# A change to a kernel

A Trainium2 kernel in raw Bass for eight cores. Each change is traced through the code before it is run; then its result is given, and at the end why.

## The inputs

From the reference program:

~~~python
kernel_name = 'mk_prb_d1_jaxref_2048_6486e7'
def setup_inputs(seed: int = 0):
    np.random.seed(seed)
    _w = jnp.asarray
    def _L0_attn_setup():
        import jax, jax.numpy as jnp
        import numpy as np
        D_MODEL = 2048
        NUM_HEADS = 16
        NUM_GROUPS = 4
        HEAD_DIM = D_MODEL // NUM_HEADS
        ROPE_THETA = 10000.0
        def apply_rope(x):
            B, S, H, Dh = x.shape
            inv_freq = 1.0 / ROPE_THETA ** (jnp.arange(0, Dh, 2, dtype=jnp.float32) / Dh)
            pos = jnp.arange(S, dtype=jnp.float32)
            ang = pos[:, None] * inv_freq[None, :]
            cos = jnp.cos(ang)[None, :, None, :]
            sin = jnp.sin(ang)[None, :, None, :]
            x1 = x[..., 0::2]
            x2 = x[..., 1::2]
            r1 = x1 * cos - x2 * sin
            r2 = x1 * sin + x2 * cos
            return jnp.stack([r1, r2], axis=-1).reshape(B, S, H, Dh)
        key = jax.random.key(seed)
        kx, kq, kk, kv, ko = jax.random.split(key, 5)
        B, S = (4, 4096)
        x = jax.random.normal(kx, (B, S, D_MODEL), dtype=jnp.float32)
        init = 0.02
        Wq = jax.random.normal(kq, (D_MODEL, D_MODEL), dtype=jnp.float32) * init
        Wk = jax.random.normal(kk, (D_MODEL, D_MODEL), dtype=jnp.float32) * init
        Wv = jax.random.normal(kv, (D_MODEL, D_MODEL), dtype=jnp.float32) * init
        Wo = jax.random.normal(ko, (D_MODEL, D_MODEL), dtype=jnp.float32) * init
        return {'x': x, 'Wq': Wq, 'Wk': Wk, 'Wv': Wv, 'Wo': Wo}
    _L0_attn_in = _L0_attn_setup()
    def _L0_ffn_setup():
        import jax, jax.numpy as jnp
        import numpy as np
        DIM = 2048
        HID = 5632
        ZERO_POINT = 128.0
        def _qlinear(x, wq, scale):
            W = (wq.astype(jnp.float32) - ZERO_POINT) * scale[:, None]
            return jnp.einsum('bsd,hd->bsh', x, W)
        key = jax.random.key(seed)
        ks = jax.random.split(key, 7)
        B, S = (4, 2048)
        sg = jax.random.uniform(ks[1], (HID,)) * (0.02 / np.sqrt(DIM)) + 0.0001
        su = jax.random.uniform(ks[3], (HID,)) * (0.02 / np.sqrt(DIM)) + 0.0001
        sd = jax.random.uniform(ks[5], (DIM,)) * (0.02 / np.sqrt(HID)) + 0.0001
        return {'x': jax.random.normal(ks[0], (B, S, DIM), dtype=jnp.float32), 'wq_gate': jax.random.randint(ks[2], (HID, DIM), 0, 256, dtype=jnp.int32), 's_gate': sg, 'wq_up': jax.random.randint(ks[4], (HID, DIM), 0, 256, dtype=jnp.int32), 's_up': su, 'wq_down': jax.random.randint(ks[6], (DIM, HID), 0, 256, dtype=jnp.int32), 's_down': sd}
    _L0_ffn_in = _L0_ffn_setup()
    _d = {
        "L0_attn_x": _L0_attn_in["x"],
        "L0_attn_Wq": _L0_attn_in["Wq"],
        "L0_attn_Wk": _L0_attn_in["Wk"],
        "L0_attn_Wv": _L0_attn_in["Wv"],
        "L0_attn_Wo": _L0_attn_in["Wo"],
        "L0_ffn_wq_gate": _L0_ffn_in["wq_gate"],
        "L0_ffn_s_gate": _L0_ffn_in["s_gate"],
        "L0_ffn_wq_up": _L0_ffn_in["wq_up"],
        "L0_ffn_s_up": _L0_ffn_in["s_up"],
        "L0_ffn_wq_down": _L0_ffn_in["wq_down"],
        "L0_ffn_s_down": _L0_ffn_in["s_down"],
    }
    _x0 = _d["L0_attn_x"]
    _d["L0_attn_x"] = jax.random.normal(jax.random.fold_in(jax.random.key(seed), 1), (2, 8192, 2048), dtype=_x0.dtype)
    del _x0
    return _d
~~~

## The kernel

This version passes the check below. Parts that the changes do not touch are left out, as marked.

~~~python
import numpy as np
import contextlib
import ml_dtypes
import concourse.bass as bass
import concourse.mybir as mybir
from concourse.bass_utils import run_bass_kernel_spmd
F32 = mybir.dt.float32
BF16 = mybir.dt.bfloat16
U8 = mybir.dt.uint8
AF = mybir.ActivationFunctionType
ALU = mybir.AluOpType
AX = mybir.AxisListType
D = 2048
HID = 5632
NH = 16
T = 2048
CH = 1024
NCH = 2
# ... lines 19 to 24 left out
KB = 1024
GP = (7, 7, 8)
GOFF = (0, 7, 14)
EARLY = 5
X1A, X2B, DAB, S1, SA, SB, S2 = range(7)
# ... lines 30 to 32 left out
        self.kind = kind
# ... lines 34 to 46 left out
        un = Unit(kind, c, len(units), n[kind], nj)
# ... lines 48 to 51 left out
        un.ld = loaded[queue]
# ... lines 53 to 73 left out
def build_program():
    nc = bass.Bass("TRN2", target_bir_lowering=False)
    dx = nc.dram_tensor("x", [T, D], F32, kind="ExternalInput").ap()
# ... lines 77 to 88 left out
    dy = nc.dram_tensor("y", [T, D], F32, kind="ExternalOutput").ap()
    scr = nc.dram_tensor("scr", [NCH, 8, 128, 2048], F32).ap()
    xnd = nc.dram_tensor("xnd", [CH, D], BF16).ap()
    BASE = 17408
    names = {}
    def at(name, shape, dt, o):
        k = names[name] = names.get(name, 0) + 1
        return nc.alloc_sbuf_tensor_at(f"{name}_{k}", shape, dt, offset=BASE + int(o))
    X7 = at("X7", [128, 7 * 4096], BF16, 0)
    R1, R2, R3 = 56 * KB, 88 * KB, 120 * KB
# ... lines 99 to 105 stand in the diff
    ACTP = [at("actp", [128, 3584], BF16, (R1 if j < 4 else R2) + 7 * KB * (j % 4)) for j in range(8)]
    ACT4 = at("actp", [128, 3584], BF16, 144 * KB)
    Vb = at("Vb", [128, 16384], BF16, R3)
    xb1 = [at("xb1", [128, 2048], F32, R3 + 8 * KB * k) for k in range(2)]
    xn1 = [at("xn1", [128, 2048], BF16, R3 + 16 * KB + 4 * KB * k) for k in range(2)]
    asum = at("asum", [128, 12288], BF16, R3)
    ASUM = {SB: 0, SA: 2048, DAB: 4096}
    ST = [at("st", [128, 2048], F32, R3 + 8 * KB * k) for k in range(2)]
    STW = [at("stw", [128, 512], F32, o) for o in (R1 + 28 * KB, 194 * KB, 196 * KB, R1 + 30 * KB, 198 * KB, 200 * KB)]
    RAW = [at("raw", [128, 4096], BF16, (152 + 8 * k) * KB) for k in range(2)]
    DF = [at("wdf", [128, 5120], BF16, (168 + 10 * k) * KB) for k in range(2)]
    SNAP = [at("snap", [128, 512], F32, (188 + 2 * k) * KB) for k in range(3)]
# ... lines 118 to 120 left out
    VT = [at("vt", [128, 576], BF16, 200 * KB + 1152 * k) for k in range(3)]
    OT = [at("outT", [128, 2048], BF16, (194 + 4 * k) * KB) for k in range(2)]
# ... lines 123 to 129 left out
    eye_b = ata("eye_b", [128, 128], BF16, 256)
# ... lines 131 to 133 left out
    sgT = ata("sgT", [128, 44], F32, 192)
    suT = ata("suT", [128, 44], F32, 192)
    sdT = ata("sdT", [128, 16], F32, 64)
    eps_t = ata("eps_t", [128, 1], F32, 16)
    bn6 = ata("bn6", [128, 96], F32, 384)
    mv2 = ata("mv2", [128, 8], F32, 32)
    stdt = ata("stdt", [128, 4], F32, 16)
# ... lines 141 to 143 left out
    eye_f = at("eye_f", [128, 128], F32, 194 * KB)
    scl_stage = at("scl_stage", [44, 384], F32, 195 * KB)
    assert BASE + m <= 229376 - 512, f"sbuf over budget: {BASE + m}"
    p0 = nc.alloc_psum_tensor("p0", [128, 512], F32)
    p1 = nc.alloc_psum_tensor("p1", [128, 512], F32)
    p2 = nc.alloc_psum_tensor("p2", [128, 512], F32)
    p3 = nc.alloc_psum_tensor("p3", [128, 512], F32)
    ps = nc.alloc_psum_tensor("ps", [128, 2048], F32)
    BA, BB, BC, BF = p0[:], p1[:], p2[:], p3[:]
    def sideb(k):
        return ps[:].bitcast(BF16)[:, k * 1024:(k + 1) * 1024]
    stx = contextlib.ExitStack()
    def sem(name):
        return stx.enter_context(nc.semaphore(name))
# ... lines 158 to 164 stand in the diff
    s_raw = [sem(f"s_raw{k}") for k in range(2)]
    s_r8 = [sem(f"s_r8{k}") for k in range(2)]
    s_do = [sem(f"s_do{k}") for k in range(6)]
    s_acc = [sem(f"s_acc{k}") for k in range(2)]
    s_scr = [sem(f"s_scr{k}") for k in range(2)]
# ... lines 170 to 175 stand in the diff
    v_agg = sem("v_agg")
    a_std = sem("a_std")
    v_rc = sem("v_rc")
    v_nmr = sem("v_nmr")
    a_xn = sem("a_xn")
    p_tr = sem("p_tr")
    a_xnt = sem("a_xnt")
    v_xnt = sem("v_xnt")
    v_xs = sem("v_xs")
    p_scl = sem("p_scl")
    a_scl = sem("a_scl")
    p_prod = sem("p_prod")
# ... lines 188 to 197 left out
    v_f = sem("v_f")
    p_tp = sem("p_tp")
    a_yt = sem("a_yt")
# ... lines 201 to 208 left out
    v_at = sem("v_at")
    DST = [Qb, Kb, Vb]
    DW = [dwq, dwk, dwv]
    UNITS = schedule()
    PER = len(UNITS) // NCH
    QKV = 24
# ... lines 215 to 220 stand in the diff
    AV_N = (1, 4, 4, 4, 4, 4, 4, 4, 3)
    AV_0 = (0, 1, 5, 9, 13, 17, 21, 25, 29)
    def staged(un, q):
# ... lines 224 to 241 left out
    def view(t, off, dims):
        row = t[:].ap[0][0]
        return bass.AP(t, off, [[row, 128]] + dims)
    def operand(un, name, j):
        if un.kind in ("qkv", "gate", "up"):
# ... lines 247 to 265 left out
    def qkv_dst(un, b, tb):
        ob = 2 * un.pr + b
        slot = PERM[ob] if un.mat == 0 else ob
# ... lines 269 to 279 stand in the diff
            if u >= 2:
                e.wait_ge(v_df, 2 * (u - 2) + 2)
                e.wait_ge(p_prod, 7 * (u - 2) + 2)
# ... lines 283 to 293 left out
        def turn_a(c, n):
            wait_scaled(e, c, n)
            b = batch(n)
            e.dma_start_transpose(view(Qb, b * 512, [[128, 4], [1, 128]]), AT[n % 4][:]).then_inc(s_at[n % 4], 16)
# ... lines 298 to 305 left out
        def load_last(un):
            k = un.op % 2
            e.wait_ge(s_acc[0], 16 * 8 * (un.c + 1))
            e.wait_ge(s_acc[1], 16 * 8 * (un.c + 1))
# ... lines 310 to 331 stand in the diff
            e.wait_ge(a_qe, 2 * last.i + 2)
            e.wait_ge(v_c, 5 * last.u + 5)
            for n in range(3):
                turn_v(c, n)
            for n in range(NBAT):
                if n == 30:
                    load_raw(UNITS[base + WO0])
                if n + 3 < NBAT:
                    turn_v(c, n + 3)
                turn_a(c, n)
            load_raw(UNITS[base + WO0 + 1])
            for k in range(8):
# ... lines 344 to 357 stand in the diff
        e.dma_start(eye_f[:], deye).then_inc(s_eye, 16)
        e.dma_start(scl_stage[0:44, 0:128], dsg).then_inc(s_scl, 16)
        e.dma_start(scl_stage[0:44, 128:256], dsu).then_inc(s_scl, 16)
        e.dma_start(scl_stage[0:16, 256:384], dsd).then_inc(s_scl, 16)
        e.dma_start(mkt[:], dmskt).then_inc(s_msk, 16)
        def load_row(i):
            if i >= 2:
                e.wait_ge(a_xn, 2 * (8 + i - 1))
            rows = CH + 128 * i
            e.dma_start(xb1[i % 2][:], dx[rows:rows + 128, :]).then_inc(s_x1[i % 2], 16)
        def store_row(i):
            e.wait_ge(a_xn, 2 * (8 + i + 1))
            e.dma_start(xnd[128 * i:128 * i + 128, :], xn1[i % 2][:]).then_inc(s_xn[i % 2], 16)
        def copy_rows(k):
            e.dma_start(dy[128 * k:128 * k + 128, :], dx[128 * k:128 * k + 128, :]).then_inc(s_yx, 16)
        def load_raw(un):
            u = un.u
            e.wait_ge(v_df, 2 * (u - 2) + 2)
            e.wait_ge(p_prod, 7 * (u - 2) + 2)
# ... lines 377 to 383 left out
        def add_partial(un):
# ... lines 385 to 392 left out
            e.dma_start(scr[un.c, un.op], ST[k][:], accum_op=ALU.add).then_inc(s_acc[k], 16)
        def add_out(un):
            if un.c == 0 and un.op == 0:
                e.wait_ge(s_yx, 16 * 16)
            for h in range(2):
                e.wait_ge(a_yt, 2 * un.i + h + 1)
                rows = dy[un.c * CH + h * 512:un.c * CH + (h + 1) * 512, :].rearrange("(j p) cc -> p j cc", p=128)
                e.dma_start(rows[:, :, un.op * 256:(un.op + 1) * 256],
                            YT[h][:].rearrange("p (j cc) -> p j cc", j=4), accum_op=ALU.add).then_inc(s_y[h], 16)
        copied = 0
        for c in range(NCH):
            base = c * PER
            if c == 0:
                e.wait_ge(a_xn, 2 * 8)
# ... lines 407 to 412 left out
            for k in range(EF0, PER):
                un = UNITS[base + k]
                if k == EF0:
                    load_raw(un)
                    load_raw(UNITS[base + k + 1])
                if k + 2 < PER and UNITS[base + k + 2].ct >= 0:
                    load_raw(UNITS[base + k + 2])
                if un.c == 0 and un.kind in ("gate", "up") and un.i >= EARLY and copied < 16:
                    copy_rows(copied)
                    copied += 1
                if un.kind == "fa":
# ... lines 424 to 430 stand in the diff
                e.wait_ge(a_qe, 2 * w.i + 1)
            elif w.kind == "wo":
                e.wait_ge(a_we, 2 * w.i + 1)
            elif w.kind == "gate":
                e.wait_ge(a_g, 4 * w.i + 1)
            elif w.kind == "up":
                e.wait_ge(v_a, 4 * w.i + 1)
            elif w.kind == "fa":
                e.wait_ge(a_f, 4 * w.i + 1)
            else:
                e.wait_ge(v_f, 4 * w.i + 1)
        def wait_c(w):
# ... lines 443 to 452 left out
            else:
                e.wait_ge(v_f, 4 * w.i + 2)
        def product(un, bank, weights, k, name, first):
            for j in range(un.nj):
                ins = e.matmul(bank, weights(un, k, j), operand(un, name, j),
                               start=(first and j == 0), stop=(j == un.nj - 1), skip_group_check=True)
            ins.then_inc(p_prod, 1)
        def last_pair_last(un, w):
# ... lines 461 to 473 left out
            e.wait_ge(v_as, 3 * (22 * un.c + GOFF[un.g] + GP[un.g]))
            for bank, weights, k, name in three:
                j = un.nj - 1
                e.matmul(bank, weights(un, k, j), operand(un, name, j), start=False, stop=True,
                         skip_group_check=True).then_inc(p_prod, 1)
        def scores(c, n):
# ... lines 480 to 487 left out
            bank = ps[:, (n % 4) * 512:(n % 4 + 1) * 512]
            for j in range(4):
                g = b * 4 + j
                ins = e.matmul(bank[:, j * 128:(j + 1) * 128], Kb[:, g * 128:(g + 1) * 128],
                               Qb[:, g * 128:(g + 1) * 128], start=True, stop=True, skip_group_check=True)
            ins.then_inc(p_sc, 1)
        def with_v(c, n):
# ... lines 495 to 502 left out
            for j in range(4):
                g = b * 4 + j
                o = (n % 2) * 1024 + j * 256
                ins = e.matmul(ps[:, o:o + 129], Qb[:, g * 128:(g + 1) * 128],
                               VT[n % 3][:, j * 144:j * 144 + 129], start=True, stop=True, skip_group_check=True)
            ins.then_inc(p_av, 1)
        def beside(un, m):
            n = scores_of(un, m)
            if n is not None:
                scores(un.c, n)
            n = av_of(un, m)
            if n is not None:
                with_v(un.c, n)
        def unit(un):
            u = un.u
            k = u - un.c * PER
# ... lines 519 to 532 stand in the diff
            else:
                if w is not None:
                    wait_b(w)
                if un.ct >= 0:
                    e.wait_ge(a_ct, un.ct + 1)
                else:
# ... lines 539 to 552 stand in the diff
                product(un, BA, diff, D1, DAB, True)
                beside(un, 3)
            e.wait_ge(a_sn, 3 * u + 1)
            e.wait_ge(v_df, 2 * u + 2)
            product(un, BB, diff, D5, X2B, False)
            beside(un, 4)
# ... lines 559 to 571 stand in the diff
            for h, tiles in ((0, (2, 1)), (1, (0, 3))):
                if un.op >= 2:
                    e.wait_ge(a_yt, 2 * (un.i - 2) + h + 1)
                bank = sideb(2 * (un.op % 2) + h)
                for j in range(4):
                    for b in range(2):
# ... lines 578 to 611 stand in the diff
            raw, df = RAW[u % 2], DF[u % 2]
            if un.ct >= 0:
                e.wait_ge(s_r8[u % 2], 16 * un.ld)
            else:
                e.wait_ge(s_raw[u % 2], 16 * un.ld)
            if u >= 2:
                e.wait_ge(p_prod, 7 * (u - 2) + 7)
            e.tensor_tensor(view(df, 0, [[n, 3], [1, n]]), view(raw, 0, [[n, 3], [1, n]]),
                            view(raw, 3 * n, [[0, 3], [1, n]]), ALU.subtract).then_inc(v_df, 1)
            e.tensor_tensor(view(df, 3 * n, [[n, 2], [1, n]]), view(raw, n, [[n, 2], [1, n]]),
                            view(raw, 0, [[0, 2], [1, n]]), ALU.subtract).then_inc(v_df, 1)
        def mask(c, n):
# ... lines 624 to 628 left out
            e.tensor_tensor(Qb[:, b * 512:(b + 1) * 512], EB[n % 4][:], mkt[:], ALU.min).then_inc(v_pm, 1)
        def inverse(c, n):
# ... lines 631 to 634 left out
            e.reciprocal(ri4[:, (n % 3) * 4:(n % 3) * 4 + 4],
                         view(ps, (n % 2) * 1024 + 128, [[256, 4]])).then_inc(v_ri, 1)
            if n % 2 == 1:
                if n >= 4:
                    e.wait_ge(s_at[n % 4], 16 * (8 * c + n // 4))
# ... lines 640 to 651 stand in the diff
                for k in range(3):
# ... lines 653 to 665 stand in the diff
                ins = e.bn_stats(bn6[:, 24 * sl + 6 * j:24 * sl + 6 * j + 6], buf[:, 512 * j:512 * (j + 1)])
            ins.then_inc(v_bn, 1)
            e.wait_ge(v_bn, n + 1)
            e.bn_aggr(mv2[:, 2 * sl:2 * sl + 2], bn6[:, 24 * sl:24 * sl + 24]).then_inc(v_agg, 1)
        def scale_of(n):
            sl = n % 4
            e.wait_ge(a_std, n + 1)
            e.reciprocal(rstd[:, sl:sl + 1], stdt[:, sl:sl + 1]).then_inc(v_rc, 1)
# ... lines 674 to 689 stand in the diff
            elif w.kind == "fz":
                e.wait_ge(v_f, 4 * w.i + 4)
            elif w.kind == "gate":
                e.wait_ge(a_g, 4 * w.i + 4)
            elif w.kind == "fa":
# ... lines 695 to 697 left out
        def beside(un, m):
            n = scores_of(un, m)
            if n is not None:
# ... lines 701 to 704 left out
        def unit(un):
            u, i = un.u, un.i
            k = u - un.c * PER
            s3, s4, s1 = SNAP
            w = UNITS[u - 1] if u > 0 else None
            if k == 16 and un.c == 0:
                e.wait_ge(s_xn[0], 16 * 4)
                e.wait_ge(s_xn[1], 16 * 4)
            if k == 8 and un.c > 0:
                e.wait_ge(s_y[0], 16 * 8 * un.c)
                e.wait_ge(s_y[1], 16 * 8 * un.c)
            if u + 1 < len(UNITS):
# ... lines 717 to 722 stand in the diff
            beside(un, 2)
            beside(un, 3)
            if un.c == 0 and k < 16 and k % 2 == 0:
                t = k // 2
                e.wait_ge(s_x1[t % 2], 16 * (t // 2 + 1))
                stats(8 + t, xb1[t % 2])
            if un.kind == "fz":
                e.wait_ge(s_scr[un.op % 2], 16 * (i // 2 + 1))
                ot, st = OT[un.op % 2], ST[un.op % 2]
                if un.op >= 2:
                    e.wait_ge(p_tp, 2 * (i - 1))
            e.wait_ge(p_prod, 7 * u + 4)
            e.wait_ge(v_c, 5 * u + 1)
            e.tensor_tensor(s3[:], s4[:], BB, ALU.subtract).then_inc(v_c, 1)
            h0, h1 = 2 * (GOFF[un.g] + un.j), 2 * (GOFF[un.g] + un.j) + 1
            o0, o1 = 2 * un.op, 2 * un.op + 1
            if un.kind == "up":
# ... lines 740 to 744 left out
                e.scalar_tensor_tensor(TMP[:, 0:512], BB, suT[:, h0:h0 + 1], G[:, 0:512],
                                       ALU.mult, ALU.mult).then_inc(v_a, 1)
# ... lines 747 to 752 stand in the diff
                wait_yf(w)
            e.tensor_tensor(s1[:], s4[:], BC, ALU.subtract).then_inc(v_c, 1)
            if un.kind == "up":
                e.scalar_tensor_tensor(TMP[:, 512:1024], BC, suT[:, h1:h1 + 1], G[:, 512:1024],
                                       ALU.mult, ALU.mult).then_inc(v_a, 1)
            if un.kind == "fz":
                e.scalar_tensor_tensor(ot[:, 512:1024], BC, sdT[:, o1:o1 + 1], st[:, 512:1024],
                                       ALU.mult, ALU.add).then_inc(v_f, 1)
            beside(un, 5)
            e.wait_ge(p_prod, 7 * u + 6)
            e.wait_ge(v_c, 5 * u + 2)
            if un.kind == "qkv":
                e.tensor_tensor(qkv_dst(un, 0, 0), by8(s3[:]), by8(BA), ALU.add).then_inc(v_c, 1)
            elif un.kind == "wo":
# ... lines 767 to 769 left out
                e.tensor_tensor(STW[p][:], s3[:], BA, ALU.add).then_inc(v_c, 1)
            else:
                e.tensor_tensor(s3[:], s3[:], BA, ALU.add).then_inc(v_c, 1)
# ... lines 773 to 776 left out
            if un.kind == "fz":
                e.wait_ge(v_c, 5 * u + 4)
                e.scalar_tensor_tensor(ot[:, 1024:1536], s3[:], sdT[:, o0:o0 + 1], st[:, 1024:1536],
                                       ALU.mult, ALU.add).then_inc(v_f, 1)
            beside(un, 6)
            e.wait_ge(p_prod, 7 * u + 7)
            e.wait_ge(v_c, 5 * u + 3)
            if un.kind == "qkv":
                e.tensor_tensor(qkv_dst(un, 1, 1), by8(s1[:]), by8(BF), ALU.add).then_inc(v_c, 1)
            elif un.kind == "wo":
# ... lines 787 to 789 left out
                e.tensor_tensor(STW[p][:], s1[:], BF, ALU.add).then_inc(v_c, 1)
            else:
                e.tensor_tensor(s1[:], s1[:], BF, ALU.add).then_inc(v_c, 1)
            if un.kind == "up":
                e.wait_ge(v_c, 5 * u + 5)
                e.scalar_tensor_tensor(act(un, X2B, un.j), s1[:], suT[:, h1:h1 + 1], G[:, 1536:2048],
# ... lines 796 to 798 left out
                tmp = view(TMP, 0, [[512, 2], [1, 512]])
                e.tensor_tensor(view(a, S1 * 512, [[512, 2], [1, 512]]), tmp,
                                view(a, X1A * 512, [[0, 2], [1, 512]]), ALU.add).then_inc(v_as, 1)
                e.tensor_tensor(view(a, SB * 512, [[512, 2], [1, 512]]), tmp,
                                view(a, X2B * 512, [[0, 2], [1, 512]]), ALU.add).then_inc(v_as, 1)
                e.tensor_tensor(act(un, DAB, un.j), act(un, X1A, un.j), act(un, X2B, un.j), ALU.subtract).then_inc(v_as, 1)
            if un.kind == "fz":
                e.wait_ge(v_c, 5 * u + 5)
# ... lines 807 to 850 stand in the diff
                    e.wait_ge(p_tp, 2 * 8 * un.c)
                for k in range(3):
                    ins = e.memset(view(VT[k], 128, [[144, 4], [1, 1]]), 1.0)
                ins.then_inc(v_one, 1)
            unit(un)
    def scalar_program(e):
        def center(un):
            u, n = un.u, un.nj * 128
            e.wait_ge(v_df, 2 * u + 2)
            blocks = view(RAW[u % 2], 0, [[3 * n, 2], [1, n]])
            e.activation(blocks, blocks, AF.Identity, bias=zp_t[:]).then_inc(a_ct, 1)
        def wait_ya(w):
            if w.kind == "up":
                e.wait_ge(v_a, 4 * w.i + 3)
            elif w.kind == "fz":
                e.wait_ge(v_f, 4 * w.i + 3)
# ... lines 867 to 879 left out
        def scaled(c, n):
# ... lines 881 to 884 left out
            for j in range(4):
                o = (n % 2) * 1024 + j * 256
                ins = e.activation(AT[n % 4][:, j * 128:(j + 1) * 128], ps[:, o:o + 128], AF.Copy,
                                   scale=ri4[:, (n % 3) * 4 + j:(n % 3) * 4 + j + 1])
            ins.then_inc(a_at, 1)
        def beside(un, m):
            n = scores_of(un, m)
            if n is not None:
                exponential(un.c, n)
            n = av_of(un, m)
            if n is not None and n % 2 == 0:
                scaled(un.c, n)
        def out_tiles(un):
            for h in range(2):
                e.wait_ge(p_tp, 2 * un.i + h + 1)
# ... lines 900 to 905 stand in the diff
            s3, s4, s1 = SNAP
            w = UNITS[u - 1] if u > 0 else None
            e.wait_ge(p_prod, 7 * u + 1)
            if w is not None:
                wait_ya(w)
            e.activation(s3[:], BB, AF.Copy).then_inc(a_sn, 1)
            beside(un, 1)
            e.wait_ge(p_prod, 7 * u + 2)
            if w is not None:
                e.wait_ge(v_c, 5 * w.u + 3)
            e.activation(s4[:], BC, AF.Copy).then_inc(a_sn, 1)
            beside(un, 2)
            e.wait_ge(p_prod, 7 * u + 3)
            if w is not None:
                e.wait_ge(v_c, 5 * w.u + 5)
            e.activation(BF, BA, AF.Copy).then_inc(a_sn, 1)
            beside(un, 3)
            if u + 1 < len(UNITS) and UNITS[u + 1].ct >= 0:
                center(UNITS[u + 1])
            if un.c == 0 and k < 16:
# ... lines 926 to 931 stand in the diff
            if k == 8 and un.c > 0:
                e.wait_ge(s_y[0], 16 * 8 * un.c)
                e.wait_ge(s_y[1], 16 * 8 * un.c)
            if un.kind == "qkv":
                e.wait_ge(v_c, 5 * u + 2)
                e.activation(qkv_dst(un, 0, 1), by8(BB), AF.Copy).then_inc(a_qe, 1)
                beside(un, 4)
                e.wait_ge(v_c, 5 * u + 3)
                e.activation(qkv_dst(un, 1, 0), by8(BC), AF.Copy).then_inc(a_qe, 1)
# ... lines 941 to 946 stand in the diff
                        e.wait_ge(s_at[p], 16 * 8 * (un.c + 1))
                p, n = staged(un, 0)
# ... lines 949 to 951 left out
                e.activation(STW[p][:], BB, AF.Copy).then_inc(a_we, 1)
# ... lines 953 to 956 left out
                e.activation(STW[p][:], BC, AF.Copy).then_inc(a_we, 1)
            if un.kind == "gate":
# ... lines 959 to 965 left out
                e.activation(G[:, 0:512], BB, AF.Silu, scale=sgT[:, h0:h0 + 1]).then_inc(a_g, 1)
                beside(un, 4)
                e.wait_ge(v_c, 5 * u + 3)
                e.activation(G[:, 512:1024], BC, AF.Silu, scale=sgT[:, h1:h1 + 1]).then_inc(a_g, 1)
                beside(un, 5)
                e.wait_ge(v_c, 5 * u + 4)
                e.activation(G[:, 1024:1536], s3[:], AF.Silu, scale=sgT[:, h0:h0 + 1]).then_inc(a_g, 1)
                beside(un, 6)
                e.wait_ge(v_c, 5 * u + 5)
                e.activation(G[:, 1536:2048], s1[:], AF.Silu, scale=sgT[:, h1:h1 + 1]).then_inc(a_g, 1)
# ... lines 976 to 981 left out
            if un.kind == "fa":
# ... lines 983 to 986 left out
                if un.c > 0 and un.g == 0 and un.op < 2:
                    e.wait_ge(v_f, 32 * un.c)
                e.wait_ge(v_c, 5 * u + 2)
                e.activation(st[:, 0:512], BB, AF.Copy, scale=sdT[:, o0:o0 + 1]).then_inc(a_f, 1)
                e.wait_ge(v_c, 5 * u + 3)
                e.activation(st[:, 512:1024], BC, AF.Copy, scale=sdT[:, o1:o1 + 1]).then_inc(a_f, 1)
                e.wait_ge(v_c, 5 * u + 4)
                e.activation(st[:, 1024:1536], s3[:], AF.Copy, scale=sdT[:, o0:o0 + 1]).then_inc(a_f, 1)
                e.wait_ge(v_c, 5 * u + 5)
                e.activation(st[:, 1536:2048], s1[:], AF.Copy, scale=sdT[:, o1:o1 + 1]).then_inc(a_f, 1)
        def root(n):
            sl = n % 4
            e.wait_ge(v_agg, n + 1)
            e.activation(stdt[:, sl:sl + 1], mv2[:, 2 * sl + 1:2 * sl + 2], AF.Sqrt, bias=eps_t[:]).then_inc(a_std, 1)
        def normalize(un):
            k = un.u
            t, sl = k // 2, (8 + k // 2) % 4
            if k % 2 == 0:
                root(8 + t)
            else:
                e.wait_ge(v_nmr, 8 + t + 1)
                if t >= 2:
                    e.wait_ge(s_xn[t % 2], 16 * (t // 2))
# ... lines 1010 to 1047 stand in the diff
        block_.gpsimd(gpsimd_program)
        block_.tensor(tensor_program)
        block_.vector(vector_program)
# ... lines 1051 to 1053 left out
def _prep_weights(Wq, Wk, Wv, Wo, wq_gate, wq_up, wq_down):
    def proj_tile(W):
        t = np.ascontiguousarray(W.T).reshape(16, 128, 8, 2, 128).transpose(2, 1, 3, 0, 4).reshape(8, 128, 4096)
        t = np.ascontiguousarray(t)
        return np.ascontiguousarray(
            t.view(np.uint8).reshape(8, 128, 4096, 4)[..., 2:4]).view(ml_dtypes.bfloat16).reshape(8, 128, 4096)
# ... lines 1060 to 1094 left out
~~~

## The check

Each version is built for the chip and then run in the instruction-level simulator with its race detector on. The run must end, and the outputs must be finite and agree with the reference within bounds. A version can fail by a data race, a semaphore race, a deadlock, NaN or inf, wrong values, a read of memory that it has not written, or a refusal by the build. The simulator fills memory that was never written with NaN and refuses most reads of bytes that still belong to an earlier tile.

## Change 1, to the kernel above

~~~diff
--- before.py
+++ after.py
@@ -99,7 +99,8 @@
     Kb = at("Kb", [128, 16384], BF16, R1)
     AT = [at("att", [128, 512], BF16, R1 + 28 * KB + 1024 * k) for k in range(4)]
     YT = [at("yt", [128, 1024], BF16, R1 + 28 * KB + 2048 * k) for k in range(2)]
-    xbuf = [at("xbuf", [128, 2048], F32, R1 + 8 * KB * k) for k in range(4)]
+    YL = [at("yl", [128, 512], BF16, 152 * KB + 1024 * b) for b in range(4)]
+    xbuf = [at("xbuf", [128, 2048], F32, (R1 if k < 4 else R3) + 8 * KB * (k % 4)) for k in range(8)]
     Qb = at("Qb", [128, 16384], BF16, R2)
     xn_b = [at("xn_b", [128, 2048], BF16, R2 + 4 * KB * k) for k in range(4)]
     TX = [at("TX", [128, 8192], BF16, o) for o in (R2 + 16 * KB, R3 + 16 * KB)]
@@ -158,7 +159,7 @@
     s_eye = sem("s_eye")
     s_scl = sem("s_scl")
     s_msk = sem("s_msk")
-    s_x = [sem(f"s_x{k}") for k in range(4)]
+    s_x = [sem(f"s_x{k}") for k in range(8)]
     s_x1 = [sem(f"s_x1{k}") for k in range(2)]
     s_xn = [sem(f"s_xn{k}") for k in range(2)]
     s_xt = sem("s_xt")
@@ -170,6 +171,7 @@
     s_vt = [sem(f"s_vt{k}") for k in range(3)]
     s_at = [sem(f"s_at{k}") for k in range(4)]
     s_yx = sem("s_yx")
+    s_yl = sem("s_yl")
     s_y = [sem(f"s_y{k}") for k in range(2)]
     v_const = sem("v_const")
     v_bn = sem("v_bn")
@@ -215,6 +217,7 @@
     EF0 = QKV
     WO0 = QKV + 2 * EARLY
     FZ0 = PER - 8
+    FA0 = QKV + 2 * GP[0] + 8
     TILES = (0, 4, 1, 5, 2, 6, 3, 7)
     SC_AT = (2, 4, 6, 7)
     AV_AT = {1: (6,), 3: (1, 3, 5), 4: (1, 3, 5, 6)}
@@ -269,11 +272,18 @@
         return DST[un.mat][:].rearrange("p (g s i) -> p g s i", s=NH, i=8)[:, tb * 64:(tb + 1) * 64, slot, :]
     def by8(ap):
         return ap.rearrange("p (g i) -> p g i", i=8)
+    def act_tiles(i):
+        return 2 * (i + 1) if i < 6 else 12 + i - 5
+    def dve_tiles(i):
+        return max(0, i - 5)
+    def turned(i, h):
+        col = TILES[i] % 4 * 128
+        if TILES[i] < 4:
+            return view(X7, X1A * 4096 + col, [[512, 8], [1, 128]]) if h == 0 else view(TX[0], 4096 + col, [[512, 8], [1, 128]])
+        return view(TX[0], col, [[512, 8], [1, 128]]) if h == 0 else view(X7, X2B * 4096 + col, [[512, 8], [1, 128]])
     def issue_x(e, k, half):
-        if k >= 4:
-            e.wait_ge(a_xn, 2 * (k - 3))
         rows = TILES[k] * 128 + 64 * half
-        e.dma_start(xbuf[k % 4][64 * half:64 * half + 64, :], dx[rows:rows + 64, :]).then_inc(s_x[k % 4], 16)
+        e.dma_start(xbuf[k][64 * half:64 * half + 64, :], dx[rows:rows + 64, :]).then_inc(s_x[k], 16)
     def sync_program(e):
         def load_raw(un):
             u = un.u
@@ -310,22 +320,15 @@
             if un.op >= 2:
                 e.wait_ge(v_f, 4 * (un.i - 1))
             e.dma_start(ST[k][:], scr[un.c, un.op]).then_inc(s_scr[k], 16)
-        def turn_rows():
-            e.wait_ge(p_prod, 7 * FZ0)
-            e.wait_ge(s_xn[0], 16 * 4)
-            e.wait_ge(s_xn[1], 16 * 4)
-            for t, o, r, q in ((X7, X1A * 4096, 0, 0), (TX[1], 0, 512, 0), (X7, X2B * 4096, 512, 1024),
-                               (TX[1], 4096, 0, 1024)):
-                e.dma_start_transpose(view(t, o, [[512, 8], [1, 512]]), xnd[r:r + 512, q:q + 1024]).then_inc(s_xt, 16)
+        def turn_rows(t, o, r, q):
+            e.dma_start_transpose(view(t, o, [[512, 8], [1, 512]]), xnd[r:r + 512, q:q + 1024]).then_inc(s_xt, 16)
         for c in range(NCH):
             base = c * PER
             if c == 0:
-                for k in range(4):
+                for k in range(8):
                     issue_x(e, k, 0)
                 load_raw(UNITS[0])
                 load_raw(UNITS[1])
-                for k in range(4, 8):
-                    issue_x(e, k, 0)
             for k in range(2 if c == 0 else 0, QKV):
                 load_raw(UNITS[base + k])
             last = UNITS[base + QKV - 1]
@@ -344,14 +347,23 @@
                 if k + 2 < 8:
                     load_raw(UNITS[base + WO0 + k + 2])
                 store_partial(UNITS[base + WO0 + k])
+            if c == 0:
+                e.wait_ge(p_prod, 7 * (FA0 + 8))
+                e.wait_ge(s_xn[0], 16 * 4)
+                e.wait_ge(s_xn[1], 16 * 4)
+                turn_rows(TX[1], 0, 512, 0)
+                turn_rows(TX[1], 4096, 0, 1024)
             load_last(UNITS[base + FZ0])
             load_last(UNITS[base + FZ0 + 1])
             if c == 0:
-                turn_rows()
+                e.wait_ge(p_prod, 7 * FZ0)
+                turn_rows(X7, X1A * 4096, 0, 0)
+                turn_rows(X7, X2B * 4096, 512, 1024)
             for k in range(2, 8):
                 load_last(UNITS[base + FZ0 + k])
         for k in range(2):
-            e.wait_ge(s_y[k], 16 * 8 * NCH)
+            e.wait_ge(s_y[k], 16 * (8 * NCH - 1))
+        e.wait_ge(s_yl, 16 * 4)
         e.wait_ge(s_yx, 16 * 16)
         e.nop()
     def gpsimd_program(e):
@@ -424,7 +436,14 @@
                     add_partial(un)
                 if un.kind == "fz" and un.op > 0:
                     add_out(UNITS[base + k - 1])
-            add_out(UNITS[base + PER - 1])
+            if c + 1 < NCH:
+                add_out(UNITS[base + PER - 1])
+        un = UNITS[-1]
+        for b, (o, h) in enumerate(((0, 1), (1, 0), (0, 0), (1, 1))):
+            e.wait_ge(a_yt, 2 * un.i + b + 1)
+            rows = dy[un.c * CH + h * 512:un.c * CH + (h + 1) * 512, :].rearrange("(j p) cc -> p j cc", p=128)
+            e.dma_start(rows[:, :, un.op * 256 + o * 128:un.op * 256 + (o + 1) * 128],
+                        YL[b][:].rearrange("p (j cc) -> p j cc", j=4), accum_op=ALU.add).then_inc(s_yl, 16)
     def tensor_program(e):
         def wait_b(w):
             if w.kind == "qkv":
@@ -519,14 +538,14 @@
             w = UNITS[u - 1] if u >= 1 else None
             if k == 0:
                 if un.c == 0:
-                    e.wait_ge(a_xnt, 8)
-                    e.wait_ge(v_xnt, 8)
+                    e.wait_ge(a_xnt, act_tiles(7))
+                    e.wait_ge(v_xnt, dve_tiles(7))
                 else:
                     e.wait_ge(s_xt, 16 * 4)
-                e.wait_ge(v_xs, 12 * (un.c + 1))
+                e.wait_ge(v_xs, 12 * un.c + 10)
             first = un.kind == "wo" and un.op == 0
             if first:
-                e.wait_ge(v_at, 10 * un.c + 6)
+                e.wait_ge(v_at, 10 * un.c + 4)
             if un.kind in ("fa", "fz") and un.op == 0:
                 e.wait_ge(v_as, 3 * (22 * un.c + GOFF[un.g] + GP[un.g] - 1))
                 last_pair_last(un, w)
@@ -539,14 +558,18 @@
                     e.wait_ge(s_raw[u % 2], 16 * un.ld)
                 product(un, BB, block, 0, SB, True)
                 beside(un, 1)
+                if k == 0:
+                    e.wait_ge(v_xs, 12 * un.c + 11)
                 if w is not None:
                     wait_c(w)
                 if first:
-                    e.wait_ge(v_at, 10 * un.c + 7)
+                    e.wait_ge(v_at, 10 * un.c + 5)
                 product(un, BC, block, 3, SA, True)
                 beside(un, 2)
                 if first:
-                    e.wait_ge(v_at, 10 * un.c + 10)
+                    e.wait_ge(v_at, 10 * un.c + 6)
+                if k == 0:
+                    e.wait_ge(v_xs, 12 * un.c + 12)
                 if w is not None:
                     e.wait_ge(v_c, 5 * w.u + 4)
                 e.wait_ge(v_df, 2 * u + 1)
@@ -559,13 +582,27 @@
             e.wait_ge(a_sn, 3 * u + 2)
             product(un, BC, diff, D2, X1A, False)
             beside(un, 5)
-            if un.kind == "fz" and un.op > 0:
-                transposes(UNITS[u - 1])
+            if w is not None and w.kind == "fz":
+                transposes(w)
+            if first:
+                e.wait_ge(v_at, 10 * un.c + 8)
             e.wait_ge(a_sn, 3 * u + 3)
             product(un, BA, diff, D7, S2, False)
             beside(un, 6)
+            if first:
+                e.wait_ge(v_at, 10 * un.c + 10)
+            if un is UNITS[-1]:
+                last_tiles(un, 0)
+                last_tiles(un, 1)
             product(un, BF, diff, D6, S1, False)
             beside(un, 7)
+        def last_tiles(un, b):
+            e.wait_ge(v_f, 4 * un.i + b + 1)
+            e.wait_ge(a_yt, 2 * un.i)
+            for j in range(4):
+                ins = e.transpose(sideb(b)[:, j * 128:(j + 1) * 128],
+                                  OT[un.op % 2][:, b * 512 + j * 128:b * 512 + (j + 1) * 128], eye_b[:])
+            ins.then_inc(p_tp, 1)
         def transposes(un):
             ot = OT[un.op % 2]
             e.wait_ge(v_f, 4 * un.i + 4)
@@ -578,34 +615,34 @@
                         o = tiles[b] * 512 + j * 128
                         ins = e.transpose(bank[:, j * 256 + b * 128:j * 256 + (b + 1) * 128], ot[:, o:o + 128], eye_b[:])
                 ins.then_inc(p_tp, 1)
-        e.wait_ge(s_eye, 16)
-        e.wait_ge(s_scl, 48)
-        e.transpose(BA[0:128, 0:44], scl_stage[0:44, 0:128], eye_f[0:44, 0:44]).then_inc(p_scl, 1)
-        e.transpose(BB[0:128, 0:44], scl_stage[0:44, 128:256], eye_f[0:44, 0:44]).then_inc(p_scl, 1)
-        e.transpose(BC[0:128, 0:16], scl_stage[0:16, 256:384], eye_f[0:16, 0:16]).then_inc(p_scl, 1)
-        e.wait_ge(v_const, 1)
+        def factors():
+            e.wait_ge(s_eye, 16)
+            e.wait_ge(s_scl, 48)
+            e.transpose(BA[0:128, 0:44], scl_stage[0:44, 0:128], eye_f[0:44, 0:44]).then_inc(p_scl, 1)
+            e.transpose(BB[0:128, 0:44], scl_stage[0:44, 128:256], eye_f[0:44, 0:44]).then_inc(p_scl, 1)
+            e.transpose(BC[0:128, 0:16], scl_stage[0:16, 256:384], eye_f[0:16, 0:16]).then_inc(p_scl, 1)
+        e.wait_ge(v_const, 4)
         for i in range(8):
+            if i == 3:
+                factors()
             for h in range(2):
                 g = 2 * i + h
                 pb = sideb(g % 4)
                 e.wait_ge(a_xn, g + 1)
                 if i >= 2:
-                    if h == 0:
-                        e.wait_ge(a_xnt, i - 1)
-                    else:
-                        e.wait_ge(v_xnt, i - 1)
+                    e.wait_ge(a_xnt, act_tiles(i - 2))
                 for j in range(8):
                     kc = h * 8 + j
                     ins = e.transpose(pb[:, j * 128:(j + 1) * 128],
                                       xn_b[i % 4][:, kc * 128:(kc + 1) * 128], eye_b[:])
                 ins.then_inc(p_tr, 1)
         e.wait_ge(a_scl, 3)
-        e.wait_ge(a_xnt, 8)
+        e.wait_ge(a_xnt, act_tiles(7))
         e.matmul(BF, eye_b[:], operand(UNITS[0], X1A, 0), start=True, stop=True, skip_group_check=True)
         for un in UNITS:
             unit(un)
-            if un.kind == "fz" and un.op == 7:
-                transposes(un)
+        last_tiles(UNITS[-1], 2)
+        last_tiles(UNITS[-1], 3)
     def vector_program(e):
         def diffs(un):
             u, n = un.u, un.nj * 128
@@ -640,12 +677,11 @@
                 e.wait_ge(v_ri, t + 1)
                 e.tensor_tensor(view(AT[n % 4], 0, [[128, 4], [1, 128]]), view(ps, (n % 2) * 1024, [[256, 4], [1, 128]]),
                                 view(ri4, (n % 3) * 4, [[1, 4], [0, 128]]), ALU.mult).then_inc(v_am, 1)
-        def attn_sums(c, q):
-            def part(name):
-                o = {X1A: 0, S2: 64, S1: 8192, X2B: 8192 + 64}[name] + 32 * q * 128
-                return view(Qb, o, [[8, 8], [128, 32], [1, 8]])
-            def dst(name):
-                return view(asum, 6144 * q + ASUM[name], [[256, 8], [8, 32], [1, 8]])
+        def part(name, q):
+            o = {X1A: 0, S2: 64, S1: 8192, X2B: 8192 + 64}[name] + 32 * q * 128
+            return view(Qb, o, [[8, 8], [128, 32], [1, 8]])
+        def attn_sum(c, q, name):
+            dst = view(asum, 6144 * q + ASUM[name], [[256, 8], [8, 32], [1, 8]])
             for k in range(4):
                 e.wait_ge(s_at[k], 16 * (8 * c + 4 * (q + 1)))
             if q == 0:
@@ -653,13 +689,18 @@
                     e.wait_ge(s_vt[k], 16 * (c * len(range(k, NBAT, 3)) + 8))
             else:
                 e.wait_ge(p_av, NBAT * (c + 1))
-            e.tensor_tensor(dst(SB), part(S1), part(X2B), ALU.add).then_inc(v_at, 1)
-            e.tensor_tensor(dst(SA), part(X1A), part(S2), ALU.add).then_inc(v_at, 1)
-            e.tensor_tensor(dst(DAB), part(X1A), part(X2B), ALU.subtract).then_inc(v_at, 1)
-            n = 10 * c + 5 * q
-            e.wait_ge(v_at, n + 2)
-            e.tensor_tensor(part(S2), part(S2), part(X2B), ALU.add).then_inc(v_at, 1)
-            e.tensor_tensor(part(S1), part(S1), part(X1A), ALU.add).then_inc(v_at, 1)
+            if name == SB:
+                e.tensor_tensor(dst, part(S1, q), part(X2B, q), ALU.add).then_inc(v_at, 1)
+            elif name == SA:
+                e.tensor_tensor(dst, part(X1A, q), part(S2, q), ALU.add).then_inc(v_at, 1)
+            else:
+                e.tensor_tensor(dst, part(X1A, q), part(X2B, q), ALU.subtract).then_inc(v_at, 1)
+        def attn_in_place(c):
+            e.wait_ge(v_at, 10 * c + 6)
+            for q in range(2):
+                e.tensor_tensor(part(S2, q), part(S2, q), part(X2B, q), ALU.add).then_inc(v_at, 1)
+            for q in range(2):
+                e.tensor_tensor(part(S1, q), part(S1, q), part(X1A, q), ALU.add).then_inc(v_at, 1)
         def stats(n, buf):
             sl = n % 4
             for j in range(4):
@@ -674,16 +715,19 @@
             e.wait_ge(v_rc, n + 1)
             e.tensor_scalar(nmr[:, sl:sl + 1], mv2[:, 2 * sl:2 * sl + 1], rstd[:, sl:sl + 1], -1.0,
                             ALU.mult, ALU.mult).then_inc(v_nmr, 1)
-        def sums(c, q):
+        def sums(c, q, n):
             col = q * 128
             tx = view(TX[c], col, [[4096, 2], [512, 8], [1, 128]])
-            e.tensor_tensor(view(X7, S1 * 4096 + col, [[4096, 2], [512, 8], [1, 128]]), tx,
-                            view(X7, X1A * 4096 + col, [[0, 2], [512, 8], [1, 128]]), ALU.add).then_inc(v_xs, 1)
-            e.tensor_tensor(view(X7, SB * 4096 + col, [[4096, 2], [512, 8], [1, 128]]), tx,
-                            view(X7, X2B * 4096 + col, [[0, 2], [512, 8], [1, 128]]), ALU.add).then_inc(v_xs, 1)
-            e.tensor_tensor(view(X7, DAB * 4096 + col, [[512, 8], [1, 128]]),
-                            view(X7, X1A * 4096 + col, [[512, 8], [1, 128]]),
-                            view(X7, X2B * 4096 + col, [[512, 8], [1, 128]]), ALU.subtract).then_inc(v_xs, 1)
+            if n == 0:
+                e.tensor_tensor(view(X7, SB * 4096 + col, [[4096, 2], [512, 8], [1, 128]]), tx,
+                                view(X7, X2B * 4096 + col, [[0, 2], [512, 8], [1, 128]]), ALU.add).then_inc(v_xs, 1)
+            elif n == 2:
+                e.tensor_tensor(view(X7, DAB * 4096 + col, [[512, 8], [1, 128]]),
+                                view(X7, X1A * 4096 + col, [[512, 8], [1, 128]]),
+                                view(X7, X2B * 4096 + col, [[512, 8], [1, 128]]), ALU.subtract).then_inc(v_xs, 1)
+            else:
+                e.tensor_tensor(view(X7, S1 * 4096 + col, [[4096, 2], [512, 8], [1, 128]]), tx,
+                                view(X7, X1A * 4096 + col, [[0, 2], [512, 8], [1, 128]]), ALU.add).then_inc(v_xs, 1)
         def wait_yf(w):
             if w.kind == "up":
                 e.wait_ge(v_a, 4 * w.i + 4)
@@ -717,6 +761,16 @@
                 diffs(UNITS[u + 1])
             if un.c == 0 and k < 16 and k % 2 == 1:
                 scale_of(8 + k // 2)
+            if k == EF0 + 6:
+                attn_sum(un.c, 0, SB)
+            if k == EF0 + 8:
+                attn_sum(un.c, 0, DAB)
+            if k == EF0 + 9:
+                attn_sum(un.c, 1, SB)
+                attn_sum(un.c, 1, SA)
+                attn_sum(un.c, 1, DAB)
+            if k == WO0:
+                attn_in_place(un.c)
             beside(un, 1)
             e.wait_ge(a_sn, 3 * u + 2)
             e.tensor_tensor(s4[:], s3[:], s4[:], ALU.add).then_inc(v_c, 1)
@@ -747,6 +801,8 @@
             if un.kind == "fz":
                 e.scalar_tensor_tensor(ot[:, 0:512], BB, sdT[:, o0:o0 + 1], st[:, 0:512],
                                        ALU.mult, ALU.add).then_inc(v_f, 1)
+            if k == EF0 + 6:
+                attn_sum(un.c, 0, SA)
             beside(un, 4)
             e.wait_ge(p_prod, 7 * u + 5)
             if w is not None:
@@ -807,44 +863,51 @@
                 e.scalar_tensor_tensor(ot[:, 1536:2048], s1[:], sdT[:, o1:o1 + 1], st[:, 1536:2048],
                                        ALU.mult, ALU.add).then_inc(v_f, 1)
             beside(un, 7)
-            if k == EF0 + 5:
-                attn_sums(un.c, 0)
-            if k == EF0 + 8:
-                attn_sums(un.c, 1)
-            if un.kind == "fz" and un.c == 0 and 3 <= un.op <= 6:
-                if un.op == 3:
+            if un.kind == "fz" and un.c == 0 and 1 <= un.op <= 6:
+                if un.op == 1:
                     e.wait_ge(s_xt, 16 * 4)
-                sums(1, un.op - 3)
-        e.wait_ge(s_eye, 16)
-        e.tensor_copy(eye_b[:], eye_f[:]).then_inc(v_const, 1)
+                for n in (2 * un.op - 2, 2 * un.op - 1):
+                    sums(1, n // 3, n % 3)
         e.memset(eps_t[:], EPS).then_inc(v_const, 1)
         e.memset(shift_t[:], SHIFT).then_inc(v_const, 1)
         e.memset(zp_t[:], -128.0).then_inc(v_const, 1)
+        def tile_stats(i):
+            e.wait_ge(s_x[i], 32)
+            stats(i, xbuf[i])
         def evict_xnt(i):
-            pb = sideb((2 * i + 1) % 4)
             e.wait_ge(p_tr, 2 * i + 2)
-            col = TILES[i] % 4 * 128
-            if TILES[i] < 4:
-                dst = view(TX[0], 4096 + col, [[512, 8], [1, 128]])
-            else:
-                dst = view(X7, X2B * 4096 + col, [[512, 8], [1, 128]])
-            e.tensor_copy(dst, pb.rearrange("p (k t) -> p k t", t=128)).then_inc(v_xnt, 1)
-        for i in range(8):
-            e.wait_ge(s_x[i % 4], 32 * (i // 4 + 1))
-            stats(i, xbuf[i % 4])
-            scale_of(i)
-            if i >= 1:
-                evict_xnt(i - 1)
-            if i == 1:
-                diffs(UNITS[0])
-            if i >= 2 and i % 2 == 0:
-                e.wait_ge(a_xnt, i)
-                e.wait_ge(v_xnt, i)
-                sums(0, TILES[i - 1] % 4)
+            e.tensor_copy(turned(i, 1), sideb((2 * i + 1) % 4).rearrange("p (k t) -> p k t", t=128)).then_inc(v_xnt, 1)
+        def tile_sums(p):
+            e.wait_ge(a_xnt, act_tiles(2 * p + 1))
+            if dve_tiles(2 * p + 1) > 0:
+                e.wait_ge(v_xnt, dve_tiles(2 * p + 1))
+            for n in range(3):
+                sums(0, p, n)
+        tile_stats(0)
+        e.wait_ge(s_eye, 16)
+        e.tensor_copy(eye_b[:], eye_f[:]).then_inc(v_const, 1)
+        scale_of(0)
+        tile_stats(1)
+        tile_stats(2)
+        scale_of(1)
+        tile_stats(3)
+        scale_of(2)
+        tile_stats(4)
+        scale_of(3)
+        tile_stats(5)
+        scale_of(4)
+        tile_sums(0)
+        tile_stats(6)
+        scale_of(5)
+        tile_stats(7)
+        scale_of(6)
+        tile_sums(1)
+        scale_of(7)
+        diffs(UNITS[0])
+        tile_sums(2)
+        evict_xnt(6)
         evict_xnt(7)
-        e.wait_ge(a_xnt, 8)
-        e.wait_ge(v_xnt, 8)
-        sums(0, TILES[7] % 4)
+        tile_sums(3)
         for un in UNITS:
             if un.u - un.c * PER == EF0:
                 if un.c > 0:
@@ -900,6 +963,9 @@
                 if un.i > 0:
                     e.wait_ge(s_y[h], 16 * un.i)
                 e.activation(YT[h][:], sideb(2 * (un.op % 2) + h), AF.Copy).then_inc(a_yt, 1)
+        def last_tile(un, b):
+            e.wait_ge(p_tp, 2 * un.i + b + 1)
+            e.activation(YL[b][:], sideb(b)[:, 0:512], AF.Copy).then_inc(a_yt, 1)
         def unit(un):
             u, i = un.u, un.i
             k = u - un.c * PER
@@ -926,6 +992,9 @@
                 normalize(un)
             if un.kind == "fz" and un.op > 0:
                 out_tiles(UNITS[u - 1])
+            if un is UNITS[-1]:
+                for b in range(4):
+                    last_tile(un, b)
             if k == 16 and un.c == 0:
                 e.wait_ge(s_xn[0], 16 * 4)
                 e.wait_ge(s_xn[1], 16 * 4)
@@ -941,6 +1010,8 @@
                 beside(un, 5)
                 beside(un, 6)
                 beside(un, 7)
+                if w is not None and w.kind == "fz":
+                    out_tiles(w)
             if un.kind == "wo":
                 if un.op == 0:
                     for p in range(4):
@@ -1010,38 +1081,44 @@
                 for h in range(2):
                     e.activation(xn1[t % 2][:, h * 1024:(h + 1) * 1024], xb1[t % 2][:, h * 1024:(h + 1) * 1024],
                                  AF.Identity, bias=nmr[:, sl:sl + 1], scale=rstd[:, sl:sl + 1]).then_inc(a_xn, 1)
-        for i in range(4):
+        for i in range(8):
             issue_x(e, i, 1)
-        for k, (dst, w, bank) in enumerate(((sgT, 44, BA), (suT, 44, BB), (sdT, 16, BC))):
-            e.wait_ge(p_scl, k + 1)
-            e.activation(dst[:], bank[0:128, 0:w], AF.Copy).then_inc(a_scl, 1)
-        e.wait_ge(v_const, 4)
-        def evict_xnt(i):
-            e.wait_ge(p_tr, 2 * i + 1)
-            col = TILES[i] % 4 * 128
-            if TILES[i] < 4:
-                dst = view(X7, X1A * 4096 + col, [[512, 8], [1, 128]])
-            else:
-                dst = view(TX[0], col, [[512, 8], [1, 128]])
-            e.activation(dst, sideb((2 * i) % 4).rearrange("p (k t) -> p k t", t=128), AF.Copy).then_inc(a_xnt, 1)
-        for i in range(8):
+        e.wait_ge(v_const, 3)
+        e.activation(stdt[:, 3:4], eps_t[:], AF.Sqrt, bias=eps_t[:])
+        def tile_rows(i):
             sl = i % 4
-            root(i)
             e.wait_ge(v_nmr, i + 1)
             if i >= 4:
                 e.wait_ge(p_tr, 2 * (i - 3))
             for h in range(2):
-                e.activation(xn_b[sl][:, h * 1024:(h + 1) * 1024], xbuf[sl][:, h * 1024:(h + 1) * 1024], AF.Identity,
+                e.activation(xn_b[sl][:, h * 1024:(h + 1) * 1024], xbuf[i][:, h * 1024:(h + 1) * 1024], AF.Identity,
                              bias=nmr[:, sl:sl + 1], scale=rstd[:, sl:sl + 1]).then_inc(a_xn, 1)
-            if i < 4:
-                issue_x(e, i + 4, 1)
-            if i >= 1:
-                evict_xnt(i - 1)
+        def evict_xnt(i):
+            for h in range(2 if i < 6 else 1):
+                e.wait_ge(p_tr, 2 * i + h + 1)
+                e.activation(turned(i, h), sideb((2 * i + h) % 4).rearrange("p (k t) -> p k t", t=128),
+                             AF.Copy).then_inc(a_xnt, 1)
+        root(0)
+        tile_rows(0)
+        root(1)
+        evict_xnt(0)
+        root(2)
+        tile_rows(1)
+        root(3)
+        tile_rows(2)
+        evict_xnt(1)
+        for i in range(3, 8):
+            if i + 1 < 8:
+                root(i + 1)
+            tile_rows(i)
+            if i == 4:
+                for k, (dst, w, bank) in enumerate(((sgT, 44, BA), (suT, 44, BB), (sdT, 16, BC))):
+                    e.wait_ge(p_scl, k + 1)
+                    e.activation(dst[:], bank[0:128, 0:w], AF.Copy).then_inc(a_scl, 1)
+            evict_xnt(i - 1)
         evict_xnt(7)
         for un in UNITS:
             unit(un)
-            if un.kind == "fz" and un.op == 7:
-                out_tiles(un)
     with stx:
         block_ = stx.enter_context(nc.Block())
         block_.sync(sync_program)
~~~

### Trace

1. Hunks in order.
 - `xbuf` grows to eight 8 KiB buffers, 4..7 at R3; `YL` is four 1 KiB tiles at 152 KiB; `s_x` becomes eight; `s_yl` is new.
 - `FA0`; helpers `act_tiles`, `dve_tiles`, `turned`; `issue_x` loses its wait.
 - Sync: `turn_rows` splits into an early TX[1] part and a late X7 part; final waits change.
 - GpSimd: the last `add_out` becomes four adds from `YL`.
 - PE: finer `v_xs` and `v_at` waits, transposes carried into the next unit, `last_tiles`, `factors()` moved.
 - DVE: `attn_sum` pieces, `attn_in_place`, chunk-1 `sums` over fz ops 1..6, a new prologue order.
 - ACT: `last_tile`, `out_tiles` in the next chunk's first unit, a new prologue with a spare Sqrt.

2. xbuf. Buffers 0..3 cover 88..120 KiB and 4..7 cover 120..152 KiB. With one buffer per tile no reuse wait is needed. Both halves add 16, and `e.wait_ge(s_x[i], 32)` takes both. R3 is next written by `xb1` loads and `xn1`. GpSimd first waits `a_xn >= 16`, so tile 7 is normalized, and that normalization followed its statistics. `xn1` at 136 KiB is written by ACT only after later DVE results. Closed.

3. Prologue cycle check. ACT runs root0, rows0, root1, evict0, root2, rows1, root3, rows2, evict1, then for i=3..7 root(i+1) (not at i=7), rows(i), at i=4 the three factor copies, evict(i-1), and last evict7. DVE runs stats0, eye, scale0, stats1, stats2, scale1, stats3, scale2, stats4, scale3, stats5, scale4, sums0, stats6, scale5, stats7, scale6, sums1, scale7.
 - rows1 needs scale1, which needs root1, issued after rows0.
 - root4 needs stats4, behind scale2, which needs root2.
 - sums0 needs `a_xnt >= 4`, given by evict1, before root4; root6 needs stats6 behind sums0.
 - sums1 needs 8, given by evict3; rows7 needs scale7 behind it. evict3 needs the PE's tile 3, which follows `factors()`, and these need only DMAs. No cycle.

4. Small statistic slots. Could scale4 overwrite `rstd` slot 0 while rows0 reads it? scale4 waits `a_std >= 5`, and root4 is behind rows2 in the strict FIFO of ScalarE. root7 is behind rows5. The spare Sqrt writes `stdt[:, 3:4]` without an increment, and root3 writes it again. Between them root0 increments `a_std`, DVE answers with `v_nmr`, and rows0 waits for that before root3. Ordered. The `v_const >= 3` wait covers eps, shift and zp, the first three DVE increments; the PE's wait for 4 adds `eye_b`.

5. Evictions. ACT counts: two for each of tiles 0..5 (12), then 13 and 14. `act_tiles(5)=12`, `act_tiles(7)=14`, `dve_tiles(7)=2`. The PE reuses the banks of tile i-2; at i=7 that is tile 5, wholly ACT, count 12. Tiles 6 and 7 keep their second halves for DVE in banks 13%4=1 and 15%4=3. `turned` gives the same destinations as the removed code: tile 7 (row block 7) h=1 goes to X2B. sums3 waits 14 and 2. Nothing is read unwritten.

6. `v_xs` at k=0. DVE order per q is n=0 (SB and S2), n=1 (S1 and SA), n=2 (DAB). The twelve counts put SB at 10, SA at 11, DAB at 12. The PE's SB product waits 12c+10, the SA product 11, the DAB product 12; S2 and S1 come later. For c=1, ops 1..6 take n=0..11, twelve in all, and op 1 waits `s_xt >= 64`, which only all four transposes reach.

7. Early TX[1], 136..152 KiB. Among others it overlaps `asum` (120..144), `xn1` (136..144) and `ACT4` (144..151). Is any of these live? FA0 = 24+14+8 = 46, so the wait is `p_prod >= 7*54`: the wo units and group 0's fa units 46..53 are done, which closes asum. The `s_xn` waits close xn1. ACT4 lies directly above asum, which fits group 0's j=4 while Qb still holds R2; the selecting lines are left out. If it serves only group 0, the wait covers it. ST ends at 136 KiB. X7 itself is written only after `p_prod >= 7*FZ0`. All four transposes share one queue, SP, with the earlier `turn_a` and `turn_v`, so the Trainium skill's warning about two transposing streams does not apply to them.

8. Attention sums. `v_at` order: SB0=1, SA0=2, DAB0=3, SB1=4, SA1=5, DAB1=6, S2 twice 7 and 8, S1 twice 9 and 10. The PE waits 4, 5, 6, 8, 10 before SB, SA, DAB, S2, S1. The in-place adds wait for 6, so raw S2 and S1 have been read; X1A and X2B stay unaltered. The first sums moved from the end of EF0+5 to the start of EF0+6 (SB), later in EF0+6 (SA) and EF0+8 (DAB), the second set from the end of EF0+8 to EF0+9, and the in-place adds to WO0: never earlier than the same waits stood. In unit WO0 the in-place adds come before the DVE waits on that unit's snaps, so the PE's wait for 8 has its producer ahead.

9. Carried transposes. At c=1, k=0, `w` is fz op 7. The PE writes banks 2 and 3 after D2; ACT runs `out_tiles(w)` at the end of the qkv branch, whose `v_c` 5u+3 needs only D2 and its earlier waits. YT lies at 116..120 KiB, inside Kb. DVE and ACT both wait at k=8 for `s_y >= 128`, which GpSimd's `add_out` for op 7 supplies. Until k=8 the wait's placement implies Q units, though the mapping is left out. OT[1], 198..202 KiB, is not rewritten until VT's memset, which waits `p_tp >= 16`.

10. Last unit, u=199 with i=15 (PER=100). transposes(14) brings `p_tp` to 30; ACT's out_tiles brings `a_yt` to 30, and `last_tiles` waits for 30. It then raises `p_tp` to 31..34, matching `last_tile`. Tiles 0 and 1 need `v_f` 61 and 62, produced from BB and BC after p_prod 7u+4 and 7u+5. So the PE's stop before the BF product is not a cycle. Tiles 2 and 3 follow BF. Previous tile order `(2,1)` for h=0 and `(0,3)` for h=1 gives tile to (o,h): 0:(0,1), 1:(1,0), 2:(0,0), 3:(1,1), exactly the GpSimd tuple.

11. YL at 152..156 KiB is in RAW[0], unit 198's buffer; unit 199 uses RAW[1]. The transposes behind `p_tp` 31 come after every product of 198 on the PE, where matmuls complete in program order, and its DVE reads preceded those. The four output blocks are disjoint in rows or columns. Final waits: `s_y` 240 each (15 adds), `s_yl` 64. Counts agree.

12. Weighing. No certain fault was met. The riskiest new access is the early TX[1] transpose over ACT4, held by `e.wait_ge(p_prod, 7 * (FA0 + 8))`; a group-1 use of ACT4 in the unseen selector would break it as a race. The forecast is a pass.

Verdict before the run: it passes the check (chance of passing: 85 in 100).

### Result

The version passed the check. It also gave the right result on a Trainium2 chip.

## Why change 1 passed

A near version failed with a data race:

~~~text
RaceCondition: Single-core race (core 0)
READ(X7_1_43) without proper synchronization with prior op WRITE(X7_1_43) which is DVE instruction #76, but this READ is only synchronized with DVE instructions through #74.
Prior Instruction I-15488 : DVE TensorTensor out=[dt.bfloat16@X7_1_43_set+12672:[[28672, 128], [512, 16], [1, 128]]] in=[dt.bfloat16@TX_1_68_set+384:[[8192, 128], [512, 16], [1, 128]], dt.bfloat16@X7_1_43_set+384:[[28672, 128], [0, 2], [512, 8], [1, 128]]] op=AluOpType.add  update:S[v_xs]++1
[cut]
~~~

From that version to this one:

~~~diff
--- before.py
+++ after.py
@@ -559,4 +559,6 @@
                 product(un, BB, block, 0, SB, True)
                 beside(un, 1)
+                if k == 0:
+                    e.wait_ge(v_xs, 12 * un.c + 11)
                 if w is not None:
                     wait_c(w)
@@ -568,5 +570,5 @@
                     e.wait_ge(v_at, 10 * un.c + 6)
                 if k == 0:
-                    e.wait_ge(v_xs, 12 * un.c + 11)
+                    e.wait_ge(v_xs, 12 * un.c + 12)
                 if w is not None:
                     e.wait_ge(v_c, 5 * w.u + 4)
@@ -583,6 +585,4 @@
             if w is not None and w.kind == "fz":
                 transposes(w)
-            if k == 0:
-                e.wait_ge(v_xs, 12 * un.c + 12)
             if first:
                 e.wait_ge(v_at, 10 * un.c + 8)
@@ -722,5 +722,5 @@
                 e.tensor_tensor(view(X7, SB * 4096 + col, [[4096, 2], [512, 8], [1, 128]]), tx,
                                 view(X7, X2B * 4096 + col, [[0, 2], [512, 8], [1, 128]]), ALU.add).then_inc(v_xs, 1)
-            elif n == 1:
+            elif n == 2:
                 e.tensor_tensor(view(X7, DAB * 4096 + col, [[512, 8], [1, 128]]),
                                 view(X7, X1A * 4096 + col, [[512, 8], [1, 128]]),
~~~

It holds because each k = 0 product waits for the `v_xs` count its operand needs. The place most easily broken is the SA operand of `product(un, BC, block, 3, SA, True)`. `sums` now issues n=0 (SB, S2), n=1 (S1, SA), n=2 (DAB), so column block q=3 brings counts 10, 11 and 12, and the PE waits 12c+10 before SB, 12c+11 before SA, 12c+12 before DAB.

In the near version n==1 was DAB, so the S1/SA add came twelfth. Its SA product had only the 12c+10 wait ahead of it; the 11 stood before DAB and the 12 after D2.

The message fits. The write starts at 12672 = 3·4096 + 384: the S1 slot, q=3. Its 16 steps of 512 run on through SA, and the input `TX_1_68` is TX[0], chunk 0. DVE #76 is two past #74, as count 12 is past 10. The cut message does not name the reader, but of the printed products only the SA one reads a slot of that write with no more than the 12c+10 wait ahead of it; the S1 product stood behind the 12. The deciding rule is the code's own counts together with the message: a read on another engine needs a wait that covers the write. The first and second hunks supply those waits, the fourth makes S1/SA the eleventh add, and the third drops the 12 that moved earlier.

The trace in hindsight. Step 6 decided it: it recounted SB at 10, SA at 11 and DAB at 12 against the three waits, the exact place where the near version broke. Two addresses are false. Step 2, "Buffers 0..3 cover 88..120 KiB": R1 is 56 KiB, so 56..88. Step 9, "YT lies at 116..120 KiB": R1 + 28 KiB gives 84..88; "inside Kb" stays true. Neither alters a conclusion. Step 7 guessed at the left-out selector of ACT4, and step 9 rested on the unseen Q/K mapping before k=8; the simulator found no race at either place, and the chip run was right.

To carry over. When one coarse semaphore wait is split into several and the producer's instructions are reordered, match each consumer's count to the position of the instruction that writes its operand, including every slot that a two-slot write covers.
